# A change to a kernel

A Trainium2 kernel in Tile. Each change is traced through the code before it is run; then its result is given, and at the end why.

## The inputs

The reference program's inputs, by name, type and shape:

~~~text
x: float32 [8, 64, 128, 128]
L0_conv_w1: float32 [32, 64, 3, 3]
L0_conv_b1: float32 [32]
L0_conv_w2: float32 [9, 32, 1, 1]
L0_conv_b2: float32 [9]
L1_conv_norm1_w: float32 [64]
L1_conv_norm1_b: float32 [64]
L1_conv_norm2_w: float32 [64]
L1_conv_norm2_b: float32 [64]
L1_conv_pe_norm_w: float32 [64]
L1_conv_pe_norm_b: float32 [64]
L1_conv_m_norm_w: float32 [2, 64]
L1_conv_in_proj_w: float32 [2, 256, 64]
L1_conv_conv_w: float32 [2, 2, 128, 4]
L1_conv_conv_b: float32 [2, 2, 128]
L1_conv_xproj_w: float32 [2, 2, 36, 128]
L1_conv_dtproj_w: float32 [2, 2, 128, 4]
L1_conv_dtproj_b: float32 [2, 2, 128]
L1_conv_A_log: float32 [2, 2, 128, 16]
L1_conv_Dp: float32 [2, 2, 128]
L1_conv_outproj_w: float32 [2, 64, 128]
L1_conv_normf_w: float32 [64]
L1_conv_resconv_w: float32 [64, 64, 3, 3]
L1_conv_resconv_b: float32 [64]
L1_conv_dw1_w: float32 [64, 64, 1, 1]
L1_conv_dw1_b: float32 [64]
L1_conv_dw2_w: float32 [64, 1, 3, 3]
L1_conv_dw2_b: float32 [64]
L1_conv_ffn_in_w: float32 [340, 64, 1, 1]
L1_conv_ffn_dw_w: float32 [340, 1, 3, 3]
L1_conv_ffn_out_w: float32 [64, 170, 1, 1]
~~~

## The kernel

This version passes the check below. Parts that the changes do not touch are left out, as marked.

~~~python
from contextlib import ExitStack
import concourse.bass as bass
import concourse.tile as tile
from concourse import mybir
from concourse.masks import make_identity
from concourse._compat import with_exitstack
F32 = mybir.dt.float32
BF16 = mybir.dt.bfloat16
AF = mybir.ActivationFunctionType
ALU = mybir.AluOpType
AX = mybir.AxisListType
PSUM = bass.MemoryType.PSUM
P = 128
C = 64
HALF = 64
W = 128
ROWS = 4
N = ROWS * W
NCH = HALF // ROWS
DI = 128
DS = 16
DTR = 4
KC = 4
DEPTH = 2
HID = 170
REST_HID = HID - P
EPS = 1e-5
T = 1024
NT = 2 * NCH * N // T
PAD = KC - 1
G = 4
U = G * G
PW = W + 2
FEED, SCAN, MID, PROD, EXP, DECAY, REST = range(7)
IMAGE = 4 * NT * U
FRONT_STEP, MIX_STEP, FFN_STEP = 24, 13, 24
FRONT_AT, MIX_AT, FFN_AT = 593, 992, 1204
SILU, SOFTPLUS, GELU = 11, 18, 11
FIRST_FRONT_AT = -199
LAST_MIX_STEP, LAST_MIX_AT, LAST_FFN_STEP, LAST_FFN_AT = 16, 826, 8, 1084
PAIRS = (
    ((0, 0), (1, 0), (2, 0), (3, 0), (2, 1), (3, 1), (0, 1), (1, 1)),
    ((2, 0), (3, 0), (0, 0), (1, 0), (0, 1), (1, 1), (2, 1), (3, 1)),
)
@with_exitstack
def kernel_body(ctx: ExitStack, tc: tile.TileContext, a: dict, out: bass.AP):
    nc = tc.nc
    x = a["x"]
    B = x.shape[0]
    def logs_and_exps():
        nc.scalar.preload_act_table_set("natural_log_exp_and_others")
    def row(v):
        return v.rearrange("(c o) -> c o", o=1)
    wp = ctx.enter_context(tc.tile_pool(name="weights", bufs=1))
    def const(shape, name, dt=F32):
        return wp.tile(shape, dt, tag=name, name=name)
    dramp = ctx.enter_context(tc.tile_pool(name="spill", bufs=1, space=bass.MemoryType.DRAM))
    def dram(shape, name):
        return dramp.tile(shape, F32, tag=name, name=name + "_dram")
    def image(name):
        return dram([C, PW * PW + PW], name)
    def pixels(img):
        return img[:, 0 : PW * PW].rearrange("c (r w) -> c r w", w=PW)
    def clear(img, lo=0, hi=PW + 1):
        nc.sync.dma_start(
            img.rearrange("c (r w) -> c r w", w=PW)[:, lo:hi],
            zero.rearrange("c (o w) -> c o w", o=1).to_broadcast([C, hi - lo, PW]),
        )
    x_img, xm_img, xn_img = image("x"), image("xm"), image("xn")
    dw_img = [image(f"dw{i}") for i in range(2)]
    def copy_x(b, i):
        r = W // NCH
        nc.sync.dma_start(pixels(x_img)[:, 1 + r * i : 1 + r * i + r, 1 : W + 1], x[b, :, r * i : r * i + r, :])
    zero = const([C, PW], "zero")
# ... lines 75 to 133 left out
    FRONT_W, MIX_W, FFN_W = 6 * 32 + P, 12 * C, 18 * P + 2 * C + P + 2 * 9
    w_dram = [dram([P, n], f"w{i}") for i, n in enumerate((FRONT_W, MIX_W, FFN_W))]
    def front_weights(t):
        v = t[:, 0 : 6 * 32].rearrange("p (i r m) -> p i r m", i=2, m=32)
        return v[:, 0], v[:, 1], t[:, 6 * 32 : FRONT_W]
    def mix_weights(t):
        v = t[:, 0:MIX_W].rearrange("p (w i r m) -> p w i r m", w=2, i=2, m=C)
        return [(v[:, w, 0], v[:, w, 1]) for w in range(2)]
    def ffn_weights(t):
        v = t[:, 0 : 18 * P].rearrange("p (i r g m) -> p i r g m", i=2, r=3, m=P)
        o = 18 * P + 2 * C
        return v[:, 0], v[:, 1], t[:, o - 2 * C : o - C], t[:, o - C : o], t[0:C, o : o + P], t[:, o + P : FFN_W]
    with tc.tile_pool(name="wspill", bufs=1) as fp, tc.tile_pool(name="wprep", bufs=2) as pp, \
            tc.tile_pool(name="wps", bufs=4, space=PSUM) as pps:
        with tc.manual_schedule():
            wt = [fp.tile([P, n], F32, tag=f"w{i}", name=f"w{i}") for i, n in enumerate((FRONT_W, MIX_W, FFN_W))]
# ... lines 150 to 152 left out
            def twice(src, n, m, k=1):
                t = pp.tile([n, k, 2, m], F32, tag=f"twice{k * m}", name="twice")
                nc.vector.tensor_copy(t[:, :, 0, :], src.rearrange("n (m k) -> n k m", k=k))
                nc.scalar.copy(t[:, :, 1, :], src.rearrange("n (m k) -> n k m", k=k))
                return t.rearrange("n k h m -> n k (h m)")
            def turned(lhsT, rhs, m, n):
                t = pps.tile([P, N], F32, tag="wps", name="turned")
                nc.tensor.matmul(t[0:m, 0:n], lhsT, rhs, start=True, stop=True)
                return t
            def to_blocks(dst, t, k, n):
                half = dst.shape[1] // 2
                nc.vector.tensor_copy(dst[0:k, 0:n], t[0:k, 0:n])
                nc.scalar.copy(dst[k : 2 * k, half : half + n], t[k : 2 * k, 0:n])
            def by_taps(rows, taps, n, k):
                m = rows.shape[1]
                t = pp.tile([P, k, m], F32, tag=f"taps{k}", name="taps")
                nc.vector.tensor_tensor(
                    t[0:n], rows.rearrange("n (o m) -> n o m", o=1).to_broadcast([n, k, m]),
                    taps.rearrange("n (k o) -> n k o", o=1).to_broadcast([n, k, m]), ALU.mult,
                )
                return t[0:n]
            logs_and_exps()
            w1n = pp.tile([32, C * 9], F32, tag="w1n", name="w1n")
            nc.sync.dma_start(w1n, a["L0_conv_w1"].rearrange("o c i j -> o (c i j)"))
            resn = pp.tile([C, C * 9], F32, tag="resn", name="resn")
            nc.sync.dma_start(resn, a["L1_conv_resconv_w"].rearrange("o c i j -> o (c i j)"))
            dw2n = pp.tile([P, 9], F32, tag="dw2n", name="dw2n")
# ... lines 180 to 183 left out
            w2n = pp.tile([9, 32], F32, tag="w2n", name="w2n")
            nc.sync.dma_start(w2n, a["L0_conv_w2"].rearrange("o c i j -> o (c i j)"))
            dw1n = pp.tile([C, C], F32, tag="dw1n", name="dw1n")
            nc.sync.dma_start(dw1n, a["L1_conv_dw1_w"].rearrange("o c i j -> o (c i j)"))
            outn = pp.tile([C, HID], F32, tag="outn", name="outn")
# ... lines 189 to 192 left out
            for part in ((0, 0, 0, P), (1, 0, HID, P), (2, 0, HID + P, REST_HID), (2, C, P, REST_HID)):
                _, _, r0, n = part
                fn = pp.tile([P, C], F32, tag="fn", name="fn", bufs=4)
                nc.sync.dma_start(fn[0:n, :], fw[r0 : r0 + n, :])
                fdn = pp.tile([P, 9], F32, tag="fdn", name="fdn", bufs=4)
# ... lines 198 to 202 left out
            both = pp.tile([P, C], F32, tag="both", name="both", bufs=1)
# ... lines 204 to 248 left out
            sel_d = fp.tile([P, G, P], F32, tag="sel_d", name="sel_d")
            negmask = fp.tile([P, G], F32, tag="negmask", name="negmask")
# ... lines 251 to 259 left out
            for l in range(DEPTH):
                nw = pp.tile([P, 1], F32, tag="nw", name="nw")
                for h in range(2):
                    nc.sync.dma_start(nw[h * C : (h + 1) * C, :], row(a["L1_conv_m_norm_w"][l]))
                inx = pp.tile([DI, C], F32, tag="inx", name="inx")
                nc.sync.dma_start(inx, a["L1_conv_in_proj_w"][l, 0:DI, :])
                inz = pp.tile([DI, C], F32, tag="inz", name="inz")
# ... lines 267 to 270 left out
                on = pp.tile([C, DI], F32, tag="on", name="on")
# ... lines 272 to 277 left out
                for d in range(2):
                    cw = pp.tile([DI, KC], F32, tag="cw", name="cw")
# ... lines 280 to 286 left out
                    xdt = pp.tile([DTR, DI], F32, tag="xdt", name="xdt")
                    nc.sync.dma_start(xdt, a["L1_conv_xproj_w"][l, d, 0:DTR, :])
                    xbc = pp.tile([2 * DS, DI], F32, tag="xbc", name="xbc")
                    nc.sync.dma_start(xbc, a["L1_conv_xproj_w"][l, d, DTR : DTR + 2 * DS, :])
                    t = turned(xbc, ident[0:32, 0:32], DI, 32)
                    nc.scalar.copy(wbc[:, l, d, :], t[:, 0:32])
                    dtn = pp.tile([DI, DTR], F32, tag="dtn", name="dtn")
                    nc.sync.dma_start(dtn, a["L1_conv_dtproj_w"][l, d])
                    dtt = pp.tile([DTR, DI], F32, tag="dtt", name="dtt")
                    nc.scalar.copy(dtt, turned(dtn, ident, DTR, DI)[0:DTR, 0:DI])
                    nc.scalar.copy(wdt[:, l, d, :], turned(xdt, dtt, DI, DI)[:, 0:DI])
                    al = pp.tile([DI, DS], F32, tag="al", name="al")
                    nc.sync.dma_start(al, a["L1_conv_A_log"][l, d])
                    nc.scalar.activation(al, al, AF.Exp)
                    for g in range(G):
                        t = turned(sel_d[:, g, :], al, P, DS)
                        m = pp.tile([P, G, G], F32, tag="am", name="am")
# ... lines 304 to 312 left out
                    dp = pp.tile([DI, 1], F32, tag="dp", name="dp")
                    nc.sync.dma_start(dp, row(a["L1_conv_Dp"][l, d]))
                    nc.vector.tensor_scalar(dskip[:, l, d, :], ident, dp, None, ALU.mult)
    x1_dram = [dram([NCH, P, N], f"x1{i}") for i in range(2)]
    h0_dram = [dram([NT, P, N], f"h0{i}") for i in range(2)]
    h1_dram = dram([NT, P, N], "h1")
    hn0_dram = [dram([C, NT * T + 2 * PAD], f"hn0{i}") for i in range(2)]
    hn1_dram = dram([C, NT * T + 2 * PAD], "hn1")
    x2_dram = dram([NCH, P, N], "x2")
    yf_dram = dram([NT, DI, T], "yf")
    for t in (*hn0_dram, hn1_dram):
        nc.sync.dma_start(t[:, 0:PAD], zero[:, 0:PAD])
        nc.sync.dma_start(t[:, PAD + NT * T :], zero[:, 0:PAD])
    def first_row(c, h):
        return 2 * ROWS * c + ROWS * h
    steps = {}
    def at(time, phase, fn, *args):
        steps.setdefault((time, phase), []).append((fn, args))
    inp = ctx.enter_context(tc.tile_pool(name="in", bufs=2))
    wk = ctx.enter_context(tc.tile_pool(name="wk", bufs=2))
    sd = ctx.enter_context(tc.tile_pool(name="between", bufs=3, space=bass.MemoryType.DRAM))
    pw = ctx.enter_context(tc.tile_pool(name="ps_w", bufs=1, space=PSUM))
    py = ctx.enter_context(tc.tile_pool(name="ps_y", bufs=1, space=PSUM))
    pm = ctx.enter_context(tc.tile_pool(name="ps_mm", bufs=1, space=PSUM))
    pb = ctx.enter_context(tc.tile_pool(name="ps_bg", bufs=1, space=PSUM))
    pa = ctx.enter_context(tc.tile_pool(name="ps_acc", bufs=1, space=PSUM))
    turn = [0]
    def w_tile(name):
        turn[0] ^= 1
        return pw.tile([P, T], F32, tag=f"w{turn[0]}", name=name)
    def mm_tile(name):
        return pm.tile([P, N], F32, tag="mm", name=name)
    def bg_tile(name):
        return pb.tile([P, N], F32, tag="bg", name=name)
    def acc_tile(name):
        return pa.tile([P, N], F32, tag="acc", name=name)
    def stage(name):
        return wk.tile([P, T], F32, tag="stage", name=name, bufs=2)
    def tmp(name):
        return wk.tile([P, N], F32, tag="tmp", name=name, bufs=12)
    def window(img, name):
        return inp.tile([P, ROWS + 2, PW], F32, tag="win", name=name, bufs=4)
    def load_shifted(dst, img, c, h):
        for i in range(2):
            lo = PW * first_row(c, h) + i
            nc.sync.dma_start(
                dst[C * i : C * i + C].rearrange("p r w -> p (r w)"), img[:, lo : lo + (ROWS + 2) * PW]
            )
    def two_halves(outs, pair, last, wins, part, start=True, stop=True):
        for h, o in enumerate(outs):
            nc.tensor.matmul(
                o, pair[:, part, :], wins[h][:, part : part + ROWS, 0:W], start=start and part == 0, stop=False
            )
        for h, o in enumerate(outs):
            rows, lo = slice(C * h, C * h + C), 2 - h
            nc.tensor.matmul(
                o, last[rows, part, :], wins[h][rows, part : part + ROWS, lo : W + lo],
                start=False, stop=stop and part == 2,
            )
    def load_window(dst, img, c):
        for h in range(2):
            lo = PW * first_row(c, h)
            nc.sync.dma_start(
                dst[C * h : C * h + C].rearrange("p r w -> p (r w)"), img[:, lo : lo + (ROWS + 2) * PW]
            )
    def tap(win, k):
        i, j = divmod(k, 3)
        return win[:, i : i + ROWS, j : j + W]
    def as_rows(ap):
        return ap.rearrange("p (r w) -> p r w", w=W)
    class Norm:
        def means(self, ps, sq):
            self.mp = ps("ms")
            for w in range(ROWS):
                nc.tensor.matmul(
                    self.mp[:, 2 * w : 2 * w + 2], sq[:, W * w : W * w + W], half_mean, start=True, stop=True
                )
        def means_out(self):
            self.r = wk.tile([P, 2 * ROWS], F32, tag="r", name="r", bufs=4)
            nc.scalar.activation(self.r, self.mp[:, 0 : 2 * ROWS], AF.Ln, bias=eps)
            nc.scalar.activation(self.r, self.r, AF.Exp, scale=-0.5)
        def spread(self, ps):
            self.rb = ps("rb")
            for w in range(ROWS):
                for h in range(2):
                    nc.tensor.matmul(
                        self.rb[C * h : C * h + C, W * w : W * w + W],
                        self.r[:, 2 * w + h : 2 * w + h + 1].to_broadcast([P, C]), ident, start=True, stop=True,
                    )
    class Bg:
        weights = None
    def load_weights(i):
        Bg.weights = inp.tile([P, FFN_W], F32, tag="bgw", name="bgw", bufs=1)
        nc.sync.dma_start(Bg.weights[:, 0 : w_dram[i].shape[1]], w_dram[i])
    class Front:
        def __init__(self, b, c):
            self.b, self.c, self.p = b, c, b % 2
            self.n1, self.n2, self.n3 = Norm(), Norm(), Norm()
            self.t, self.wbk, self.alone = {}, {}, False
        def load_xa(self):
            self.xa = [window(x_img, "xa") for h in range(2)]
            for h in range(2):
                load_shifted(self.xa[h], x_img, self.c, h)
        def load_xb(self):
            self.xb = window(x_img, "xb")
            load_window(self.xb, x_img, self.c)
        def hidden(self, i):
            pair, last, _ = front_weights(Bg.weights)
            if i == 0:
                self.hp = acc_tile("hp")
            two_halves([self.hp[32 * h : 32 * h + 32, :] for h in range(2)], pair, last, self.xa, i)
        def hidden_out(self):
            self.ha = tmp("ha")
            nc.scalar.activation(hv[0:64, :], self.hp[0:64, :], AF.Identity, bias=b1)
            nc.scalar.activation(self.ha[0:64, :], self.hp[0:64, :], AF.Abs, bias=b1)
        def logits(self):
            self.lp = bg_tile("lp")
            for r in range(ROWS):
                o = self.lp[:, 18 * r : 18 * r + 18]
                nc.tensor.matmul(o, hv[:, W * r : W * r + W], w2v, start=True, stop=False)
                nc.tensor.matmul(o, self.ha[0:64, W * r : W * r + W], w2a, start=False, stop=True)
        def less_max(self):
            shape = [P, 2 * ROWS, 9]
            lp = self.lp[:, 0 : 18 * ROWS].rearrange("p (g k) -> p g k", k=9)
            mx = wk.tile([P, 2 * ROWS, 1], F32, tag="mx", name="mx", bufs=1)
            nc.vector.tensor_reduce(mx, lp, AX.X, ALU.max)
            self.lg = wk.tile(shape, F32, tag="lg", name="lg", bufs=1)
            nc.vector.tensor_tensor(self.lg, lp, mx.to_broadcast(shape), ALU.subtract)
        def exps(self):
            nc.scalar.activation(self.lg, self.lg, AF.Exp)
        def sums(self):
            self.sm = wk.tile([P, 2 * ROWS, 1], F32, tag="sm", name="sm", bufs=1)
            nc.vector.tensor_reduce(self.sm, self.lg, AX.X, ALU.add)
            nc.vector.reciprocal(self.sm, self.sm)
        def softmax(self):
            nc.gpsimd.tensor_tensor(self.lg, self.lg, self.sm.to_broadcast([P, 2 * ROWS, 9]), ALU.mult)
            self.sp = wk.tile([P, ROWS, 3, 18], BF16, tag="sp", name="sp", bufs=1)
        def piece(self, i):
            nc.scalar.copy(self.sp[:, :, i, :], self.lg.rearrange("p (r h) k -> p r (h k)", h=2))
        def less_piece(self, i):
            lg = self.lg.rearrange("p (r h) k -> p r (h k)", h=2)
            nc.gpsimd.tensor_tensor(lg, lg, self.sp[:, :, i, :], ALU.subtract)
        def turn(self):
            self.tp = pb.tile([54, ROWS, W], BF16, tag="bg", name="tp")
            for r in range(ROWS):
                nc.tensor.transpose(self.tp[:, r, :], self.sp[:, r, :, :].rearrange("p a k -> p (a k)"), identb)
        def turned(self):
            self.wt = wts[self.c % 2]
            nc.scalar.copy(self.wt[0:54, :], self.tp.rearrange("p r w -> p (r w)"))
        def weight(self, k):
            if not self.alone:
                self.wb = bg_tile("wb")
            else:
                if k % 2 == 0:
                    self.wbs = w_tile("wb")
                self.wb = self.wbs[:, N * (k % 2) : N * (k % 2) + N]
            self.wbk[k] = self.wb
            nc.tensor.matmul(self.wb, sel_k[:, k].rearrange("k h c -> k (h c)"), self.wt, start=True, stop=True)
        def weighted(self, k):
            self.t[k] = tmp("t")
            nc.vector.tensor_tensor(as_rows(self.t[k]), tap(self.xb, k), as_rows(self.wbk.pop(k)), ALU.mult)
        def gather(self, k):
            if self.alone and k == 0:
                self.x1 = self.t.pop(k)
            elif self.alone:
                nc.vector.tensor_tensor(self.x1, self.x1, self.t.pop(k), ALU.add)
            if self.alone:
                return
            if k == 0:
                self.acc = acc_tile("acc")
            nc.tensor.matmul(self.acc, ident, self.t.pop(k), start=(k == 0), stop=(k == 8))
        def filtered(self):
            if not self.alone:
                self.x1 = tmp("x1")
                nc.scalar.copy(self.x1, self.acc)
        def store_x1(self):
            nc.sync.dma_start(x1_dram[self.p][self.c], self.x1)
        def centered(self, ps, src):
            self.cp = ps("cp")
            nc.tensor.matmul(self.cp, center, getattr(self, src), start=True, stop=True)
        def centered_out(self):
            self.hc, self.sq = tmp("hc"), tmp("sq")
            nc.scalar.activation(self.sq, self.cp, AF.Square)
            nc.scalar.copy(self.hc, self.cp)
        def scaled(self, norm):
            nc.vector.tensor_tensor(self.hc, self.hc, norm.rb, ALU.mult)
        def first_norm(self):
            self.xn = self.hc
            nc.scalar.activation(self.xn, self.xn, AF.Identity, bias=vec["norm1_b"], scale=vec["norm1_w"])
        def pointwise(self):
            _, _, dw1 = front_weights(Bg.weights)
            self.dp = acc_tile("dwp")
            nc.tensor.matmul(self.dp, dw1, self.xn, start=True, stop=True)
        def pointwise_out(self):
            self.dwt = tmp("dwt")
            nc.scalar.activation(self.dwt, self.dp, AF.Identity, bias=vec["dw1_b"])
        def store_rows(self, img, t):
            for h in range(2):
                r0 = 1 + first_row(self.c, h)
                nc.sync.dma_start(
                    pixels(img)[:, r0 : r0 + ROWS, 1 : W + 1], as_rows(getattr(self, t)[C * h : C * h + C, :])
                )
        def second_norm(self):
            self.h0, self.sq = self.hc, tmp("sq")
            nc.scalar.activation(self.h0, self.h0, AF.Identity, bias=vec["pe_norm_b"], scale=vec["pe_norm_w"])
            nc.scalar.activation(self.sq, self.h0, AF.Square)
        def store_h(self):
            nc.sync.dma_start(h0_dram[self.p][self.c], self.h0)
        def third_norm(self):
            self.hn = tmp("hn")
            nc.vector.tensor_tensor(self.hn, self.h0, self.n3.rb, ALU.mult)
        def store_hn(self):
            for h in range(2):
                lo = PAD + N * (2 * self.c + h)
                nc.sync.dma_start(hn0_dram[self.p][:, lo : lo + N], self.hn[C * h : C * h + C, :])
        def plan(self, a):
            n1, n2, n3 = self.n1, self.n2, self.n3
            b = a - FRONT_STEP
            self.alone = a + FRONT_STEP < -2
            at(b - 5, REST, self.load_xa)
            for i in range(3):
                at(b + 1 + i, REST, self.hidden, i)
            at(b + 6, DECAY, self.hidden_out)
            at(b + 21, REST, self.logits)
            at(b + 23, DECAY, self.less_max)
            at(b + 23, DECAY, self.exps)
            at(b + 25, MID, self.sums)
            at(b + 25, REST, self.softmax)
            for i in range(3):
                at(b + 26 + 2 * i, DECAY, self.piece, i)
                if i < 2:
                    at(b + 27 + 2 * i, REST, self.less_piece, i)
            at(b + 31, REST, self.turn)
            at(b + 32, DECAY, self.turned)
            at(a + 6, REST, self.load_xb)
            for k in range(9):
                t = a + k + (k >= 3)
                at(t + 11, REST, self.weight, k)
                at(t + 12, MID, self.weighted, k)
                at(t + 13, REST, self.gather, k)
            at(a + 23, DECAY, self.filtered)
            at(a + 23, REST, self.store_x1)
            at(a + 23, REST, self.centered, acc_tile, "x1")
            at(a + 24, DECAY, self.centered_out)
            at(a + 25, REST, lambda: n1.means(bg_tile, self.sq))
            at(a + 26, DECAY, n1.means_out)
            at(a + 27, REST, n1.spread, bg_tile)
            at(a + 29, MID, self.scaled, n1)
            at(a + 29, DECAY, self.first_norm)
            at(a + 30, REST, self.pointwise)
            at(a + 31, DECAY, self.pointwise_out)
            at(a + 31, REST, self.store_rows, dw_img[self.p], "dwt")
            at(a + 31, REST, self.centered, acc_tile, "xn")
            at(a + 32, DECAY, self.centered_out)
            at(a + 33, REST, lambda: n2.means(acc_tile, self.sq))
            at(a + 34, DECAY, n2.means_out)
            at(a + 35, REST, n2.spread, acc_tile)
            at(a + 37, MID, self.scaled, n2)
            at(a + 37, DECAY, self.second_norm)
            at(a + 37, REST, self.store_h)
            at(a + 38, REST, lambda: n3.means(bg_tile, self.sq))
            at(a + 39, DECAY, n3.means_out)
            at(a + 47, REST, n3.spread, bg_tile)
            at(a + 49, MID, self.third_norm)
            at(a + 49, REST, self.store_hn)
    def plan_front(b, a):
        for i in range(NCH if b else 0):
            at(a - FRONT_STEP - 24 + i, REST, copy_x, b, i)
        at(a - FRONT_STEP - 3, REST, load_weights, 0)
        for c in range(NCH):
            Front(b, c).plan(a + FRONT_STEP * c)
    class Mix(Front):
        def load_conv(self, img, name, h):
            if h == 0:
                setattr(self, name, [])
            getattr(self, name).append(window(img, name))
            load_shifted(getattr(self, name)[h], img, self.c, h)
        def conv(self, which, win, i):
            pair, last = mix_weights(Bg.weights)[which]
            if i == 0:
                self.cv = acc_tile("cv")
            outs = [self.cv[C * h : C * h + C, :] for h in range(2)]
            two_halves(outs, pair, last, getattr(self, win), i, stop=(which == 0))
        def branch_out(self):
            self.dwv = tmp("dwv")
            nc.scalar.activation(self.dwv, self.cv, AF.Identity, bias=vec["dw2_b"])
        def load_h(self):
            self.h0 = tmp("h0")
            nc.sync.dma_start(self.h0, h0_dram[self.p][self.c])
        def add_h(self):
            nc.tensor.matmul(self.cv, ident, self.h0, start=False, stop=True)
        def load_x1(self):
            self.x1 = tmp("x1")
            nc.sync.dma_start(self.x1, x1_dram[self.p][self.c])
        def times(self):
            nc.vector.scalar_tensor_tensor(self.dwv, self.cv, vec["resconv_b"], self.dwv, ALU.add, ALU.mult)
        def plus(self):
            nc.gpsimd.tensor_tensor(self.x1, self.x1, self.dwv, ALU.add)
        def store_x2(self):
            nc.sync.dma_start(x2_dram[self.c], self.x1)
        def norm(self):
            nc.scalar.activation(self.hc, self.hc, AF.Identity, bias=vec["norm2_b"], scale=vec["norm2_w"])
        def plan(self, a):
            n1 = self.n1
            for h in range(2):
                at(a - 6 + h, REST, self.load_conv, dw_img[self.p], "dww", h)
# ... lines 619 to 621 left out
                at(a + i, REST, self.conv, 0, "dww", i)
                at(a + 3 + i, REST, self.conv, 1, "xmw", i)
            at(a + 3, DECAY, self.branch_out)
            at(a + 2, REST, self.load_x1)
            at(a + 5, REST, self.add_h)
            at(a + 8, MID, self.times)
            at(a + 8, REST, self.plus)
            at(a + 10, REST, self.store_x2)
            at(a + 10, REST, self.centered, bg_tile, "x1")
            at(a + 11, DECAY, self.centered_out)
            at(a + 12, REST, lambda: n1.means(bg_tile, self.sq))
            at(a + 13, DECAY, n1.means_out)
            at(a + 16, REST, n1.spread, bg_tile)
            at(a + 18, MID, self.scaled, n1)
            at(a + 18, DECAY, self.norm)
            at(a + 18, REST, self.store_rows, xn_img, "hc")
    def plan_mix(b, a, step):
        at(a - 4, REST, load_weights, 1)
        for c in range(NCH):
            Mix(b, c).plan(a + step * c)
    class Ffn:
        def __init__(self, b, c):
            self.b, self.c, self.alone = b, c, b == B - 1
            self.win, self.ga = {}, {}
        def load(self, h):
            if not self.alone:
                self.win[h] = window(xn_img, "fw")
            else:
                if h == 0:
                    self.fw = wk.tile([P, 2, T], F32, tag="bu", name="fw", bufs=4)
                self.win[h] = self.fw[:, h, 0 : (ROWS + 2) * PW].rearrange("p (r w) -> p r w", w=PW)
            load_shifted(self.win[h], xn_img, self.c, h)
        def conv(self, g, part):
            wpair, wlast, _, _, _, _ = ffn_weights(Bg.weights)
            if part == 0 and self.alone:
                w = w_tile("fp")
                self.p = [w[:, 0:N], w[:, N:T]]
            elif part == 0:
                self.p = [acc_tile("fp"), bg_tile("fp")]
            if g == 2:
                self.rest = self.p
# ... lines 663 to 670 left out
            for i in ((0,), (1,), (2,), ())[part]:
                for o, h, m in outs:
                    nc.tensor.matmul(
                        o, wpair[:, i, g, m], self.win[h][:, i : i + ROWS, 0:W], start=(i == 0), stop=False
                    )
            for i in ((), (), (0,), (1, 2))[part]:
                for o, h, m in outs:
                    rows, lo = slice(C * h, C * h + C), 2 - h
                    nc.tensor.matmul(
                        o, wlast[rows, i, g, m], self.win[h][rows, i : i + ROWS, lo : W + lo],
                        start=False, stop=(i == 2),
                    )
        def before_taps(self):
            _, _, _, _, win_b, _ = ffn_weights(Bg.weights)
            self.banks = [acc_tile("f1"), bg_tile("f1"), mm_tile("f1"), py.tile([P, N], F32, tag="y", name="f1")]
            for i, bank in enumerate(self.banks):
                lo = C * (i < 2)
                for h in range(2):
                    r0 = 3 * (i % 2)
                    nc.tensor.matmul(
                        bank[C * h : C * h + C, 0 : 3 * PW], win_b[:, lo : lo + C],
                        self.win[h][0:C, r0 : r0 + 3, :], start=True, stop=True,
                    )
        def before_taps_out(self):
            self.pre = wk.tile([P, 2, T], F32, tag="hs", name="f1", bufs=3)
            for i, bank in enumerate(self.banks):
                lo = 3 * PW * (i % 2)
                nc.scalar.copy(self.pre[:, i // 2, lo : lo + 3 * PW], bank[:, 0 : 3 * PW])
        def taps(self, i):
            _, _, _, _, _, wtap_b = ffn_weights(Bg.weights)
            win = self.pre[:, i, 0 : (ROWS + 2) * PW].rearrange("p (r w) -> p r w", w=PW)
            o = tmp("gt" if i == 0 else "ct")
            for k in range(9):
                w = wtap_b[:, 9 * (1 - i) + k : 9 * (1 - i) + k + 1]
                if k == 0:
                    nc.vector.tensor_scalar(as_rows(o), tap(win, k), w, None, ALU.mult)
                else:
# ... lines 708 to 712 left out
        def first_out(self, h):
            self.ga[h] = tmp("ga")
            nc.scalar.copy(self.ga[h], self.p[h])
        def gelus(self):
            if self.alone:
                nc.scalar.activation(self.gt, self.gt, AF.Gelu)
            else:
                self.gt = tmp("gt")
                nc.scalar.activation(self.gt, self.rest[0], AF.Gelu)
            for h in range(2):
                nc.scalar.activation(self.ga[h], self.ga[h], AF.Gelu)
            if not self.alone:
                logs_and_exps()
        def rest_times(self):
            nc.vector.tensor_tensor(self.gt, self.gt, self.rest[1], ALU.mult)
        def times(self, h):
            nc.vector.tensor_tensor(self.ga[h], self.ga[h], self.p[h], ALU.mult)
        def load_x2(self):
            self.o = tmp("o")
            nc.sync.dma_start(self.o, x2_dram[self.c])
        def project(self):
            _, _, wout_a, wout_b, _, _ = ffn_weights(Bg.weights)
            self.op = bg_tile("fo")
            o = [self.op[C * h : C * h + C, :] for h in range(2)]
            for h in range(2):
                nc.tensor.matmul(o[h], wout_a, self.ga[h], start=True, stop=False)
            for h in range(2):
                rows = slice(C * h, C * h + REST_HID)
                nc.tensor.matmul(o[h], wout_b[rows, :], self.gt[rows, :], start=False, stop=self.alone)
            if not self.alone:
                nc.tensor.matmul(self.op, ident, self.o, start=False, stop=True)
        def add(self):
            if self.alone:
                nc.vector.tensor_tensor(self.o, self.o, self.op, ALU.add)
            else:
                nc.scalar.copy(self.o, self.op)
        def store(self):
            for h in range(2):
                r0 = first_row(self.c, h)
                nc.sync.dma_start(
                    out[self.b, :, r0 : r0 + ROWS, :].rearrange("c r w -> c (r w)"), self.o[C * h : C * h + C, :]
                )
        def plan(self, a):
# ... lines 756 to 765 left out
            else:
                groups = ((0, 0, self.first_out, 5), (6, 2, None, 0), (14, 1, self.times, 20))
                gelus, out = GELU, 20
            for t, g, end, to in groups:
                for i in range(4):
                    at(a + t + (0 if self.alone else i), REST, self.conv, g, i)
# ... lines 772 to 779 left out
    def plan_ffn(b, a, step):
        at(a - (10 if step == LAST_FFN_STEP else 4), REST, load_weights, 2)
        for c in range(NCH):
            Ffn(b, c).plan(a + step * c)
    gelu_times = {IMAGE * b + FFN_AT + FFN_STEP * c + GELU for b in range(B - 1) for c in range(NCH)}
# ... lines 785 to 790 left out
    class Chunk:
# ... lines 792 to 804 left out
        def load_hn(self):
            lo = T * self.t + (PAD if self.d else 0)
            hn = hn1_dram if self.l else hn0_dram[self.b % 2]
            self.hn2 = inp.tile([P, T + 2], F32, tag="hn2", name="hn2", bufs=1)
            for i in range(2):
                nc.sync.dma_start(
                    self.hn2[C * i : C * i + C, :], hn[:, lo + i : lo + i + T + 2]
                )
        def conv(self, h):
            if h == 0:
                self.xc = inp.tile([P, T], F32, tag="xc", name="xc", bufs=3)
            s = halves[h]
            self.xp = getattr(self, "xp", []) + [mm_tile("xp")]
            for i in range(2):
                nc.tensor.matmul(
                    self.xp[h], wx[:, self.l, self.d, i, :], self.hn2[:, s.start + 2 * i : s.stop + 2 * i],
                    start=(i == 0), stop=(i == 1),
                )
        def conv_out(self, h):
            nc.scalar.activation(
                self.xc[:, halves[h]], self.xp[h], AF.Identity, bias=cbias[:, self.l, self.d : self.d + 1]
            )
        def gate(self, h):
            rows, off = (slice(0, C), 0) if self.d else (slice(C, P), PAD - 1)
            self.zp = getattr(self, "zp", []) + [mm_tile("zp")]
            for i, s in enumerate(halves):
                nc.tensor.matmul(
                    self.zp[h][C * i : C * i + C, :], wz[rows, self.l, C * h : C * h + C],
                    self.hn2[rows, s.start + off : s.stop + off], start=True, stop=True,
                )
        def gate_out(self, h):
            if h == 0:
                self.gt = stage("gate")
            nc.scalar.copy(self.gt[:, halves[h]], self.zp[h])
        def silu(self):
            nc.scalar.activation(self.xc, self.xc, AF.Silu)
            if self.second:
                nc.scalar.activation(self.gt, self.gt, AF.Silu)
            logs_and_exps()
        def store_gate(self):
            self.gt_d = sd.tile([DI, T], F32, tag="gate", name="gate_dram", bufs=4)
            nc.sync.dma_start(self.gt_d, self.gt)
            self.gt = {}
        def load_gate(self, h):
            self.gt[h] = tmp("gate")
            nc.sync.dma_start(self.gt[h], self.gt_d[:, halves[h]])
        def step(self, h):
            self.dp = getattr(self, "dp", []) + [mm_tile("dp")]
            nc.tensor.matmul(
                self.dp[h], wdt[:, self.l, self.d, :], self.xc[:, halves[h]], start=True, stop=True
            )
        def step_out(self, h):
            if h == 0:
                self.dt = stage("dt")
            nc.scalar.activation(
                self.dt[:, halves[h]], self.dp[h], AF.Identity, bias=dtb[:, self.l, self.d : self.d + 1]
            )
        def softplus(self):
            dt = self.dt
            nc.scalar.activation(dt, dt, AF.Softplus)
            logs_and_exps()
        def bc(self):
            self.bcp = mm_tile("bcp")
            for i, s in enumerate(halves):
                nc.tensor.matmul(
                    self.bcp[32 * i : 32 * i + 32, :], wbc[:, self.l, self.d, :], self.xc[:, s],
                    start=True, stop=True,
                )
        def bc_out(self):
            self.bcs = tmp("bc")
            nc.scalar.copy(self.bcs[0:64, :], self.bcp[0:64, :])
        def store_bc(self):
            self.bc_d = sd.tile([2 * DS, T + 64], F32, tag="bc", name="bc_dram")
            for i, s in enumerate(halves):
                nc.sync.dma_start(self.bc_d[:, s], self.bcs[32 * i : 32 * i + 32, :])
        def store_dt(self):
            self.dt_d = sd.tile([DI, T], F32, tag="dt", name="dt_dram")
            nc.sync.dma_start(self.dt_d, self.dt)
        def dtx(self):
            self.du = stage("du")
            nc.gpsimd.tensor_tensor(self.du, self.dt, self.xc, ALU.mult)
        def store_du(self):
            self.du_d = sd.tile([DI, T], F32, tag="du", name="du_dram")
            nc.sync.dma_start(self.du_d, self.du)
        def load_channels(self, what, gp):
            src = {"dup": "du_d", "dtp": "dt_d"}[what]
            dst = inp.tile([P, 2, T], F32, tag=what, name=what, bufs=2)
            for n in range(G):
                nc.sync.dma_start(
                    dst.rearrange("(d n) g t -> n d g t", n=G)[n],
                    getattr(self, src)[64 * gp : 64 * gp + 64, :].rearrange("(g d) t -> d g t", g=2),
                )
            getattr(self, what)[gp] = dst
        def load_states(self, what, jp):
            lo = 2 * G * jp + (DS if what == "cp" else 0)
            dst = inp.tile([P, 2, T], F32, tag=f"{what}{jp}", name=what, bufs=1)
            for n in range(G):
                nc.sync.dma_start(
                    dst.rearrange("(d n) g t -> n d g t", n=G)[n],
                    self.bc_d[lo : lo + 2 * G, 0:T]
                    .rearrange("(o j n) t -> n o j t", o=1, j=2)[n].to_broadcast([32, 2, T]),
                )
            getattr(self, what)[jp] = dst
        def on_pool(self, u):
            if u % 2 or u % 8 == 4 or self.t0 + u - 1 in gelu_times:
                return False
            return True
        def over_pair(self, what, k):
            j = self.pairs[k][0]
            src = getattr(self, what)[j // 2][:, j % 2, :]
            return src.rearrange("p (o t) -> p o t", o=1).to_broadcast([P, 2, T])
        def drive(self, k):
            bu = wk.tile([P, 2, T], F32, tag="bu", name="bu", bufs=4)
            nc.gpsimd.tensor_tensor(bu, self.dup[self.pairs[k][1]], self.over_pair("bp", k), ALU.mult)
            self.bus[k] = bu
        def decay(self, u):
            k, i = divmod(u, 2)
            j, gp = self.pairs[k]
            g = 2 * gp + i
            w = w_tile("w")
            nc.scalar.activation(
                w, self.dtp[gp][:, i, :], AF.Exp, scale=a_neg[:, self.l, self.d, g, j : j + 1]
            )
            self.ws[u] = w
        def scan(self, u):
            k, i = divmod(u, 2)
            if u == 0:
                if self.first:
                    self.state = wk.tile([P, U], F32, tag="state", name="state")
                    nc.vector.memset(self.state, 0.0)
                else:
                    self.state = self.prev.state
            if i == 0:
                self.hss[k] = wk.tile([P, 2, T], F32, tag="hs", name="hs", bufs=3)
            w, hs, bu, s0 = self.ws.pop(u), self.hss[k][:, i, :], self.bus[k][:, i, :], self.column(u)
            to = hs if self.on_pool(u) else w
            if self.d == 0:
                nc.vector.tensor_tensor_scan(to, w, bu, s0, ALU.mult, ALU.add)
            else:
                nc.vector.tensor_tensor_scan(to[:, ::-1], w[:, ::-1], bu[:, ::-1], s0, ALU.mult, ALU.add)
            if self.on_pool(u):
                self.keep(u, to)
            else:
                self.ws[u] = w
        def column(self, u):
            (j, gp), i = self.pairs[u // 2], u % 2
            at = G * j + 2 * gp + i
            return self.state[:, at : at + 1]
        def keep(self, u, h):
            nc.scalar.copy(self.column(u), h[:, T - 1 : T] if self.d == 0 else h[:, 0:1])
        def product(self, u):
            k, i = divmod(u, 2)
            j, hs = self.pairs[k][0], self.hss[k][:, i, :]
            c = self.cp[j // 2][:, j % 2, :]
            if self.on_pool(u):
                nc.gpsimd.tensor_tensor(hs, hs, c, ALU.mult)
            else:
                w = self.ws.pop(u)
                nc.vector.tensor_tensor(hs, w, c, ALU.mult)
                self.keep(u, w)
        def collect(self, k):
            hs, gp = self.hss.pop(k), self.pairs[k][1]
            if k % 4 == 0:
                self.y = py.tile([P, N], F32, tag="y", name="y")
                for h, s in enumerate(halves):
                    nc.tensor.matmul(
                        self.y[C * h : C * h + C, :], dskip[:, self.l, self.d, C * gp : C * gp + C], self.xc[:, s],
                        start=True, stop=False,
                    )
            for h, s in enumerate(halves):
                for i in range(2):
                    lo = C * h + 32 * i
                    nc.tensor.matmul(
                        self.y[lo : lo + 32, :], sel_y, hs[:, i, s], start=False, stop=(k % 4 == 3)
                    )
        def load_yf(self, h):
            self.yf = tmp("yf")
            nc.sync.dma_start(self.yf, yf_dram[self.t][:, halves[h]])
        def add_yf(self):
            nc.tensor.matmul(self.y, ident, self.yf, start=False, stop=False)
        def y_out(self, h):
            self.yv[h] = tmp("yv")
            if self.second:
                nc.vector.tensor_tensor(self.yv[h], self.y, self.gt[h], ALU.mult)
            else:
                nc.scalar.copy(self.yv[h], self.y)
        def store_y(self, h):
            nc.sync.dma_start(yf_dram[self.t][:, halves[h]], self.yv[h])
        def load_h(self):
            self.h = wk.tile([P, N], F32, tag="h", name="h", bufs=2)
            nc.sync.dma_start(self.h, h1_dram[self.t] if self.l else h0_dram[self.b % 2][self.t])
        def project(self):
            self.op = mm_tile("op")
            for h in range(2):
                nc.tensor.matmul(
                    self.op, wo[:, self.l, h].rearrange("p i c -> p (i c)"), self.yv[h], start=(h == 0), stop=False
                )
            nc.tensor.matmul(self.op, ident, self.h, start=False, stop=True)
        def residual(self):
            nc.scalar.copy(self.h, self.op)
        def store_h(self):
            nc.sync.dma_start(h1_dram[self.t], self.h)
        def square(self):
            self.sq = tmp("sq")
            nc.scalar.activation(self.sq, self.op, AF.Square)
        def normed(self):
            self.hn = tmp("hn")
            nc.vector.tensor_tensor(self.hn, self.h, self.norm.rb, ALU.mult)
        def weighted(self):
            nc.scalar.activation(self.hn, self.hn, AF.Copy, scale=vec["normf_w"])
        def store_hn(self):
            for i in range(2):
                src = self.hn[C * i : C * i + C, :]
                if self.l == 0:
                    lo = PAD + T * self.t + N * i
                    nc.sync.dma_start(hn1_dram[:, lo : lo + N], src)
                else:
                    r0 = 1 + 2 * ROWS * self.t + ROWS * i
                    nc.sync.dma_start(pixels(xm_img)[:, r0 : r0 + ROWS, 1 : W + 1], as_rows(src))
        def plan(self):
            b = self.t0 - 2 * U
            def feed(t, fn, *args):
                if self.beside_front:
                    at(t, FEED, fn, *args)
                else:
                    at(t - 1, REST, fn, *args)
# ... lines 1031 to 1062 left out
            for u in range(U):
                at(b + u - 2, EXP, self.decay, u)
                at(b + u, SCAN, self.scan, u)
                at(b + u + self.on_pool(u), FEED if self.on_pool(u) else PROD, self.product, u)
            for h in range(2):
                if self.second:
# ... lines 1069 to 1071 left out
                if self.second:
                    at(b + 8 * h + 11, MID, self.y_out, h)
                else:
                    at(b + 8 * h + 11, DECAY, self.y_out, h)
                    at(b + 8 * h + 12, REST, self.store_y, h)
            if not self.second:
                return
            b += U
            n = self.norm
            at(b + 2, REST, self.load_h)
            feed(b + 5, self.project)
# ... lines 1083 to 1087 left out
            at(b + 13, DECAY, n.means_out)
            feed(b + 17, n.spread, mm_tile)
            at(b + 19, MID, self.normed)
            if self.l:
                at(b + 20, DECAY, self.weighted)
            at(b + 20, REST, self.store_hn)
    chunks = [Chunk(i) for i in range(len(order))]
    for i, c in enumerate(chunks):
        c.prev = chunks[i - 1] if i else None
        c.plan()
    rows = -(-(PW + 1) // NCH)
    for t, step, img in ((FIRST_FRONT_AT - 20, 2, dw_img[0]), (64, 8, xm_img), (192, 8, xn_img), (320, 8, dw_img[1])):
        for i in range(NCH):
            lo, hi = rows * i, min(rows * i + rows, PW + 1)
            if lo < hi:
                at(t + step * i, REST, clear, img, lo, hi)
    for b in range(B):
        a, last = IMAGE * b, b == B - 1
        plan_front(b, a - IMAGE + FRONT_AT if b else FIRST_FRONT_AT)
        plan_mix(b, a + (LAST_MIX_AT if last else MIX_AT), LAST_MIX_STEP if last else MIX_STEP)
        plan_ffn(b, a + (LAST_FFN_AT if last else FFN_AT), LAST_FFN_STEP if last else FFN_STEP)
    with tc.manual_schedule():
        for key in sorted(steps):
            for fn, args in steps[key]:
                fn(*args)
_INS = [
    "x", "L0_conv_w1", "L0_conv_b1", "L0_conv_w2", "L0_conv_b2", "L1_conv_norm1_w", "L1_conv_norm1_b",
    "L1_conv_norm2_w", "L1_conv_norm2_b", "L1_conv_pe_norm_w", "L1_conv_pe_norm_b", "L1_conv_m_norm_w",
    "L1_conv_in_proj_w", "L1_conv_conv_w", "L1_conv_conv_b", "L1_conv_xproj_w", "L1_conv_dtproj_w",
    "L1_conv_dtproj_b", "L1_conv_A_log", "L1_conv_Dp", "L1_conv_outproj_w", "L1_conv_normf_w",
    "L1_conv_resconv_w", "L1_conv_resconv_b", "L1_conv_dw1_w", "L1_conv_dw1_b", "L1_conv_dw2_w",
    "L1_conv_dw2_b", "L1_conv_ffn_in_w", "L1_conv_ffn_dw_w", "L1_conv_ffn_out_w",
]
def kernel(**inputs):
    import numpy as _np
    import concourse.bacc as _bacc
    import concourse.tile as _tile
    from concourse.bass_utils import run_bass_kernel_spmd as _run
    nc = _bacc.Bacc("TRN2", target_bir_lowering=False, num_devices=1, dynamic_dma_scratch_size=2048)
    arrays, args = {}, {}
    for name in _INS:
        v = _np.ascontiguousarray(inputs[name])
        arrays[f"in_{name}"] = v
        args[name] = nc.dram_tensor(f"in_{name}", v.shape, mybir.dt.from_np(v.dtype), kind="ExternalInput").ap()
    out = nc.dram_tensor("out_0", arrays["in_x"].shape, F32, kind="ExternalOutput").ap()
    with _tile.TileContext(nc) as tc:
        kernel_body(tc, args, out)
    r = _run(nc, [arrays], core_ids=[0])
    return r.results[0]["out_0"]
~~~

## The check

Each version is built for the chip and then run in the instruction-level simulator with its race detector on. The run must end, and the outputs must be finite and agree with the reference within bounds. A version can fail by a data race, a semaphore race, a deadlock, NaN or inf, wrong values, a read of memory that it has not written, or a refusal by the build. The simulator fills memory that was never written with NaN and refuses most reads of bytes that still belong to an earlier tile. Tile gives a tile its slot at its first write; tiles of one tag take their slots in the order in which the code first writes them, while other ready work may be reordered; a deadlock over slots is found when the kernel is built. The race detector takes semaphore waits and drains, with what follows from them, as order. Queue order serves between TensorE's matmuls and transposes, except in the row-tile case below; on another engine it does not order a compute instruction's write after an earlier compute instruction's read, whatever the distance. It also counts as data races, when nothing orders them, two engines on one PSUM bank and 32-partition quadrant, reads included; two matmuls from different row tiles of one tiling mode into one bank and quadrant; and two Pool instructions in which different Q7 cores both read or both write the same 16 partitions, the cores being counted from each operand's start partition. A wait on an engine's compute instruction covers its earlier compute instructions. Most reads of SBUF or PSUM bytes last written under another tensor's name are refused, padding included.

## Change 1, to the kernel above

~~~diff
--- before.py
+++ after.py
@@ -34,7 +34,7 @@
 FEED, SCAN, MID, PROD, EXP, DECAY, REST = range(7)
 IMAGE = 4 * NT * U
 FRONT_STEP, MIX_STEP, FFN_STEP = 24, 13, 24
-FRONT_AT, MIX_AT, FFN_AT = 593, 992, 1204
+FRONT_AT, MIX_AT, FFN_AT = 593, 990, 1202
 SILU, SOFTPLUS, GELU = 11, 18, 11
 FIRST_FRONT_AT = -199
 LAST_MIX_STEP, LAST_MIX_AT, LAST_FFN_STEP, LAST_FFN_AT = 16, 826, 8, 1084
@@ -349,7 +349,7 @@
     def stage(name):
         return wk.tile([P, T], F32, tag="stage", name=name, bufs=2)
     def tmp(name):
-        return wk.tile([P, N], F32, tag="tmp", name=name, bufs=12)
+        return wk.tile([P, N], F32, tag="tmp", name=name, bufs=11)
     def window(img, name):
         return inp.tile([P, ROWS + 2, PW], F32, tag="win", name=name, bufs=4)
     def load_shifted(dst, img, c, h):
@@ -532,7 +532,7 @@
             at(b - 5, REST, self.load_xa)
             for i in range(3):
                 at(b + 1 + i, REST, self.hidden, i)
-            at(b + 6, DECAY, self.hidden_out)
+            at(b + 5, DECAY, self.hidden_out)
             at(b + 21, REST, self.logits)
             at(b + 23, DECAY, self.less_max)
             at(b + 23, DECAY, self.exps)
@@ -547,7 +547,7 @@
             at(a + 6, REST, self.load_xb)
             for k in range(9):
                 t = a + k + (k >= 3)
-                at(t + 11, REST, self.weight, k)
+                at(t + 11, DECAY, self.weight, k)
                 at(t + 12, MID, self.weighted, k)
                 at(t + 13, REST, self.gather, k)
             at(a + 23, DECAY, self.filtered)
@@ -572,9 +572,10 @@
             at(a + 37, REST, self.store_h)
             at(a + 38, REST, lambda: n3.means(bg_tile, self.sq))
             at(a + 39, DECAY, n3.means_out)
-            at(a + 47, REST, n3.spread, bg_tile)
-            at(a + 49, MID, self.third_norm)
-            at(a + 49, REST, self.store_hn)
+            end = a + (49 if self.c < NCH - 1 else 43)
+            at(end - 2, REST, n3.spread, bg_tile)
+            at(end, MID, self.third_norm)
+            at(end, REST, self.store_hn)
     def plan_front(b, a):
         for i in range(NCH if b else 0):
             at(a - FRONT_STEP - 24 + i, REST, copy_x, b, i)
@@ -631,10 +632,10 @@
             at(a + 11, DECAY, self.centered_out)
             at(a + 12, REST, lambda: n1.means(bg_tile, self.sq))
             at(a + 13, DECAY, n1.means_out)
-            at(a + 16, REST, n1.spread, bg_tile)
-            at(a + 18, MID, self.scaled, n1)
-            at(a + 18, DECAY, self.norm)
-            at(a + 18, REST, self.store_rows, xn_img, "hc")
+            at(a + 14, REST, n1.spread, bg_tile)
+            at(a + 16, MID, self.scaled, n1)
+            at(a + 16, DECAY, self.norm)
+            at(a + 16, REST, self.store_rows, xn_img, "hc")
     def plan_mix(b, a, step):
         at(a - 4, REST, load_weights, 1)
         for c in range(NCH):
@@ -692,7 +693,7 @@
                         self.win[h][0:C, r0 : r0 + 3, :], start=True, stop=True,
                     )
         def before_taps_out(self):
-            self.pre = wk.tile([P, 2, T], F32, tag="hs", name="f1", bufs=3)
+            self.pre = wk.tile([P, 2, T], F32, tag="hs", name="f1", bufs=4)
             for i, bank in enumerate(self.banks):
                 lo = 3 * PW * (i % 2)
                 nc.scalar.copy(self.pre[:, i // 2, lo : lo + 3 * PW], bank[:, 0 : 3 * PW])
@@ -906,9 +907,9 @@
                 )
             getattr(self, what)[jp] = dst
         def on_pool(self, u):
-            if u % 2 or u % 8 == 4 or self.t0 + u - 1 in gelu_times:
-                return False
-            return True
+            if u == 9:
+                return self.i % 2 == 1
+            return u % 2 == 0 and u % 8 != 4 and self.t0 + u - 1 not in gelu_times
         def over_pair(self, what, k):
             j = self.pairs[k][0]
             src = getattr(self, what)[j // 2][:, j % 2, :]
@@ -935,33 +936,32 @@
                 else:
                     self.state = self.prev.state
             if i == 0:
-                self.hss[k] = wk.tile([P, 2, T], F32, tag="hs", name="hs", bufs=3)
+                self.hss[k] = wk.tile([P, 2, T], F32, tag="hs", name="hs", bufs=4)
             w, hs, bu, s0 = self.ws.pop(u), self.hss[k][:, i, :], self.bus[k][:, i, :], self.column(u)
             to = hs if self.on_pool(u) else w
             if self.d == 0:
                 nc.vector.tensor_tensor_scan(to, w, bu, s0, ALU.mult, ALU.add)
             else:
                 nc.vector.tensor_tensor_scan(to[:, ::-1], w[:, ::-1], bu[:, ::-1], s0, ALU.mult, ALU.add)
-            if self.on_pool(u):
-                self.keep(u, to)
-            else:
+            if not self.on_pool(u):
                 self.ws[u] = w
         def column(self, u):
             (j, gp), i = self.pairs[u // 2], u % 2
             at = G * j + 2 * gp + i
             return self.state[:, at : at + 1]
-        def keep(self, u, h):
-            nc.scalar.copy(self.column(u), h[:, T - 1 : T] if self.d == 0 else h[:, 0:1])
+        def last(self, h):
+            return h[:, T - 1 : T] if self.d == 0 else h[:, 0:1]
         def product(self, u):
             k, i = divmod(u, 2)
             j, hs = self.pairs[k][0], self.hss[k][:, i, :]
             c = self.cp[j // 2][:, j % 2, :]
             if self.on_pool(u):
+                nc.gpsimd.tensor_copy(self.column(u), self.last(hs))
                 nc.gpsimd.tensor_tensor(hs, hs, c, ALU.mult)
             else:
                 w = self.ws.pop(u)
                 nc.vector.tensor_tensor(hs, w, c, ALU.mult)
-                self.keep(u, w)
+                nc.scalar.copy(self.column(u), self.last(w))
         def collect(self, k):
             hs, gp = self.hss.pop(k), self.pairs[k][1]
             if k % 4 == 0:
@@ -1123,7 +1123,7 @@
     import concourse.bacc as _bacc
     import concourse.tile as _tile
     from concourse.bass_utils import run_bass_kernel_spmd as _run
-    nc = _bacc.Bacc("TRN2", target_bir_lowering=False, num_devices=1, dynamic_dma_scratch_size=2048)
+    nc = _bacc.Bacc("TRN2", target_bir_lowering=False, num_devices=1, dynamic_dma_scratch_size=1024)
     arrays, args = {}, {}
     for name in _INS:
         v = _np.ascontiguousarray(inputs[name])
~~~

### Trace

1. Hunks in order.
- `MIX_AT` 992→990, `FFN_AT` 1204→1202: Mix and Ffn of non-last images, the tags `bgw`, `acc`, `bg`, `win`, `tmp`, and `gelu_times`.
- `tmp` bufs 12→11: [128,512] fp32, 2048 B per partition each.
- `hidden_out` b+6→b+5: reads `hp` (acc), writes `hv` and `ha` (tmp).
- `weight` REST→DECAY: `wb` in bg, or the w0/w1 banks when alone.
- Front of c=15: `n3.spread` a+41, `third_norm` and `store_hn` a+43; bg, tmp, `hn0_dram`.
- Mix: `n1.spread` a+14, `scaled`/`norm`/`store_rows` a+16; bg, `xn_img`.
- `hs` bufs 3→4 at both sites: [128,2,1024] fp32, 8192 B each.
- `on_pool`: u=9 goes to Pool when `self.i` is odd.
- `keep` removed: the state column is copied in `product`, by GpSimd or ScalarE.
- `dynamic_dma_scratch_size` 2048→1024.

2. Space. Growth is +8192 (hs) −2048 (tmp) −1024 (scratch, if counted per partition) = +5120 B. The `const` tiles are left out, so the total cannot be formed. Every printed DMA is `nc.sync.dma_start`, which is HWDGE. The Trainium skill, "DMA: Bandwidth & Descriptors", places only the SWDGE rings in the SBUF carveout. No printed DMA uses the smaller scratch.

3. The bg bank in Front (bufs=1). Times are relative to chunk c's a, and the next chunk has b'=a.
- `wb` k is written at a+11,12,13,15,…,20 (k=0..8) and read at MID one step later.
- Question: is wb k+1 written before wb k is read? `weight(1)` sits at (a+12, DECAY=5) and `weighted(0)` at (a+12, MID=2). The read comes first in every trip.
- `weighted(2)` is at a+14. The previous chunk's `n3.means` is at (a+14, REST) and `means_out` at (a+15, DECAY). `weight(3)` is now also at (a+15, DECAY).
- Append order decides this. `Front(b, c).plan` runs with c ascending, so chunk c−1's `means_out` is in the list first and reads `ms` before `wb` takes the slot.
- `weighted(8)` at (a+21, MID) precedes `logits` at (a+21, REST).
- `turned` of the next chunk is at (a+32, DECAY), that is a'+8, clear of a'+11.
- With `alone` (a < −26, chunks 0 to 7 of image 0), w tiles alternate. `weight(2)` at a+13 takes the other tag. `weight(4)` at (a+16, DECAY) follows `weighted(1)` at a+13. `decay` is EXP=4 and `weighted` is MID, so the phase move crosses neither.

4. `hidden_out` at b+5. The `hidden` parts are issued at b+1..b+3, so `hp` is complete. The next acc tile is chunk c−1's `dwp` at its a+30 = b+6. `hv` is last read by `logits` at b+21 of the earlier chunk, which is b−3. The order holds, and `ha` lives one step longer.

5. Last Front against Mix. For image b+1, a15 = 593+360 = 953 relative to IMAGE·b.
- `n3.means` is at 991 REST, `means_out` at 992 DECAY, `spread` at 994 REST, `third_norm` at 996 MID.
- Mix c=0 has a=990. Its first bg tile is `cp` at 1000, so rb's life 994–996 is free. The old times (1000–1002) would have met it.
- acc: Front `n2.spread` at 988, `scaled` at (990, MID). Mix `cv` is first written at (990, REST), after that read.
- `load_weights(1)` at 986 overwrites `bgw`. The last Front reader is `pointwise` at 983.
- `r` is written at 992, before `spread` reads it at 994.

6. Mix in steady state, step 13. The bg tiles are `cp` a+10 to a+11, `ms` a+12 to a+13 DECAY, and `rb` a+14 REST to a+16 MID. The next `cp` is at a+23, so no two lives overlap. With the last image's step of 16, the next `cp` is at a+26.

7. Mix against Ffn. Mix c=15 has a=1185.
- `cv` is last read by `times` at 1193, and `rb` at 1201 MID.
- `store_rows` writes `xn_img` at 1201. Ffn c=0 allocates `acc`/`bg` at (1202, REST).
- `load_weights(2)` at 1198 follows the last conv at 1190.
- Ffn c=15 has a=1562, with `project` near 1582. The next Front weights load at 1024+593−27 = 1590, two steps further away than before.
- IMAGE = 4·16·16 = 1024 agrees with these offsets.
- Where `xm_img` rows become ready against Mix loads moved two steps earlier depends on `Chunk.__init__` and left-out lines of Mix.plan. This is not decided here.

8. `on_pool` and `self.i`. `Chunk(i)` receives i; whether `__init__` stores it is left out. For u=9, k=4 and i=1.
- On odd chunks, `scan(9)` writes `hs[:,1,:]` directly and `self.ws[9]` is popped and not restored. `product(9)` at (b+10, FEED) takes the pool branch and pops nothing.
- `on_pool(9)` depends only on `self.i`, so plan and trace agree.
- Is `collect(4)` issued before b+10? Its time is left out. `collect` for k%4==0 allocates `y`, whose previous tile is read by `y_out(0)` at b+11, so it cannot come before b+11. That is after b+10.
- `cp` is used one step later; its reload times are left out.

9. The GpSimd copy `nc.gpsimd.tensor_copy(self.column(u), self.last(hs))`.
- Both operands are SBUF fp32 [128,1]. In the pool branch the source is `hs`, never the PSUM `w`, so it is legal for Pool.
- The scan wrote `hs[:,i,:]` in full before this read.
- The column was read as `s0` by `scan(u)` one step earlier, which is a cross-engine write after read on the `state` tile. The reader is the next chunk's scan of that column.
- PAIRS differ between chunks. Pair (2,0) is k=2 in one order and k=0 in the other. The tightest case is k=7 (u=14, product at b+15), column (1,1), read at k=5 of the next chunk, b+26. The write precedes it.

10. The neighbour on Pool: `nc.gpsimd.tensor_tensor(hs, hs, c, ALU.mult)` overwrites the column just read. Question: is this write after read ordered?
- The Trainium skill, "GPSIMD Engine Reference", warns that consecutive Pool instructions are no barrier between cores; that queue order does not serve for this write after read follows from the check's text, which lets it order no such pair off TensorE.
- All operands start at partition 0 and span 128, so core k touches partitions 16k..16k+15 in both instructions. The different-core rule is not met.
- Both accesses are to the pool tile `hs`, outside any `tile_critical`. Tile records the write-after-read edge from the tile's access history and emits the wait.

11. The removed `keep` in `scan` took with it a ScalarE read of `hs` that the Pool multiply waited on. The Pool copy replaces it. In the non-pool branch `nc.scalar.copy(self.column(u), self.last(w))` is the old code: VectorE and ScalarE read one PSUM tile, which Tile serialises per bank.

12. `tmp` with 11 slots. Front lives, counted at a+14:
- chunk c: `t2`, and `t1` until its gather;
- chunk c−1: `h0`, `sq`;
- chunk c+1: `ha`.

This gives about five, and at a+24 `x1`, `hc`, `sq`, the old `h0` and `hn` give five again. The Chunk side adds `bc`, two `gate`, `yf`, two `yv`, `sq`, `hn`, at times partly left out. A peak near 10 to 11 is possible, but a count above 11 does not follow from the printed lines.

13. Weighing. No printed line gives a certain fault. Of what remains, three possibilities are weighed, in the order they would be met:
- an SBUF refusal from +5 KiB;
- a slot deadlock on `tmp` at 11;
- a race on the Pool copy.

The riskiest new access is the Pool read of `self.last(hs)` followed by the in-place multiply. It closes because both lines act on the tile from `wk.tile([P, 2, T], F32, tag="hs", ...)`, tracked by Tile, with equal start partitions. The forecast is a pass.

Verdict before the run: it passes the check (chance of passing: 66 in 100).

### Result

The version passed the check. It also gave the right result on a Trainium2 chip.

## Why change 1 passed

A near version deadlocked:

~~~text
DeadlockException: Deadlock detected!
Tile rb_26581 (needed by I-26582, InstMatmult from kernel.py::398) is waiting for a slot of tag 'bg' of pool 'ps_bg' (bufs=1); all of that tag's slots are held by fp_26562.
If the tiles on a line above must be live at the same time, raise bufs= for their tag or give some of them another tag.
  line 1132, in kernel: with _tile.TileContext(nc) as tc:
~~~

From that version to this one:

~~~diff
--- before.py
+++ after.py
@@ -35,5 +35,5 @@
 IMAGE = 4 * NT * U
 FRONT_STEP, MIX_STEP, FFN_STEP = 24, 13, 24
-FRONT_AT, MIX_AT, FFN_AT = 593, 992, 1202
+FRONT_AT, MIX_AT, FFN_AT = 593, 990, 1202
 SILU, SOFTPLUS, GELU = 11, 18, 11
 FIRST_FRONT_AT = -199
@@ -573,7 +573,8 @@
             at(a + 38, REST, lambda: n3.means(bg_tile, self.sq))
             at(a + 39, DECAY, n3.means_out)
-            at(a + 47, REST, n3.spread, bg_tile)
-            at(a + 49, MID, self.third_norm)
-            at(a + 49, REST, self.store_hn)
+            end = a + (49 if self.c < NCH - 1 else 43)
+            at(end - 2, REST, n3.spread, bg_tile)
+            at(end, MID, self.third_norm)
+            at(end, REST, self.store_hn)
     def plan_front(b, a):
         for i in range(NCH if b else 0):
@@ -632,8 +633,8 @@
             at(a + 12, REST, lambda: n1.means(bg_tile, self.sq))
             at(a + 13, DECAY, n1.means_out)
-            at(a + 16, REST, n1.spread, bg_tile)
-            at(a + 18, MID, self.scaled, n1)
-            at(a + 18, DECAY, self.norm)
-            at(a + 18, REST, self.store_rows, xn_img, "hc")
+            at(a + 14, REST, n1.spread, bg_tile)
+            at(a + 16, MID, self.scaled, n1)
+            at(a + 16, DECAY, self.norm)
+            at(a + 16, REST, self.store_rows, xn_img, "hc")
     def plan_mix(b, a, step):
         at(a - 4, REST, load_weights, 1)
~~~

The tightest place is the hand-over of the one `bg` bank (`ps_bg`, `bufs=1`) from the last Mix chunk to the first Ffn chunk. The code gives the rule: steps are issued by `sorted(steps)`, and a `bg` tile gets the slot only after the last read of the tile before it has run.

In the near version Mix c=15 has a = 992+13·15 = 1187, so `n1.spread` writes `rb` at (1203, REST). Ffn c=0 starts at 1202. There `self.p = [acc_tile("fp"), bg_tile("fp")]` is taken, and its parts are issued at `a + t + i`, 1202 to 1205. `rb` asks for the slot while `fp` is unfinished. Its matmul stands on TensorE ahead of the remaining `fp` matmuls, so neither tile can finish. The message names this pair: `rb_26581` waits for `'bg'`, held by `fp_26562`. The build gave no program.

Here `MIX_AT` = 990 gives a = 1185. `at(a + 14, REST, n1.spread, bg_tile)` writes `rb` at 1199, and `at(a + 16, MID, self.scaled, n1)` reads it at 1201, before `fp` at 1202. By count, either Mix edit alone writes `rb` at 1201 and reads it at (1203, MID), so `rb` takes the slot first and `fp` at 1202 waits for that read. The passing kernel above has the same spacing (`rb` at 1203 and 1205, `fp` at 1204), but no run of either edit alone is shown.

The trace in hindsight. Step 7 decided it: `rb` read at 1201, `fp` allocated at 1202, the pair the message names.

- Step 4 names the wrong chunk: the `dwp` at b+6 belongs to chunk c−2, whose a is b−24. The time and the order hold.
- Step 12 counts `hn` at a+24, but `third_norm` of the earlier chunk first writes it at a+25.
- Steps 7, 8 and 12 rested on left-out lines: `xm_img` loads, `self.i`, `collect` and `cp` times, and Chunk `tmp` lives.

The result settles SBUF space (+5120 B), `tmp` at 11 slots, and the ordering of the Pool copy against the in-place multiply.

To carry over. When schedule offsets move in a kernel whose stages share a PSUM tag with `bufs=1`, compute the absolute times at each stage boundary. Check that no tile of that tag is first written on TensorE ahead of matmuls that the tile before it still needs.
